# A change to a kernel

A Trainium2 kernel in raw Bass. Each change is traced through the code before it is run; then its result is given, and at the end why.

## The inputs

From the reference program:

~~~python
kernel_name = 'mk_prb_d1_jaxref_r8_7a0c65'
_drawn_inputs = setup_inputs
def setup_inputs(seed: int=0):
    np.random.seed(seed)
    _w = jnp.asarray
    def _L0_attn_setup():
        import jax, jax.numpy as jnp
        import numpy as np
        H = 16
        RMS_EPS = 1.1920928955078125e-07
        NORM_EPS = 1e-12
        def _rms_norm(t):
            ms = jnp.mean(t * t, axis=-1, keepdims=True)
            return t * jax.lax.rsqrt(ms + RMS_EPS)
        key = jax.random.key(seed)
        k1, k2, k3 = jax.random.split(key, 3)
        B, N, C = (2, 256, 128)
        x = jax.random.normal(k1, (B, N, C), dtype=jnp.float32)
        w_qkv = jax.random.normal(k2, (3 * C, C), dtype=jnp.float32) * C ** (-0.5)
        w_proj = jax.random.normal(k3, (C, C), dtype=jnp.float32) * C ** (-0.5)
        return {'x': x, 'w_qkv': w_qkv, 'w_proj': w_proj}
    _L0_attn_in = _L0_attn_setup()
    def _L0_ffn_setup():
        import jax, jax.numpy as jnp
        import numpy as np
        B, M, D = (4, 256, 128)
        N, P = (64, 32)
        key = jax.random.key(seed)
        k1, k2, k3, k4 = jax.random.split(key, 4)
        x = jax.random.normal(k1, (B, M, D), dtype=jnp.float32)
        phi = jax.random.normal(k2, (D, N, P), dtype=jnp.float32) * (1.0 / np.sqrt(D))
        W = jax.random.normal(k3, (N, D, D), dtype=jnp.float32) * (1.0 / np.sqrt(D))
        b = jax.random.normal(k4, (N, D), dtype=jnp.float32) * 0.01
        return {'x': x, 'phi': phi, 'W': W, 'b': b}
    _L0_ffn_in = _L0_ffn_setup()
    _d = {'L0_attn_x': _L0_attn_in['x'], 'L0_attn_w_qkv': _L0_attn_in['w_qkv'], 'L0_attn_w_proj': _L0_attn_in['w_proj'], 'L0_ffn_phi': _L0_ffn_in['phi'], 'L0_ffn_W': _L0_ffn_in['W'], 'L0_ffn_b': _L0_ffn_in['b']}
    _x0 = _d['L0_attn_x']
    _d['L0_attn_x'] = jax.random.normal(jax.random.fold_in(jax.random.key(seed), 1), (8, 512, 128), dtype=_x0.dtype)
    del _x0
    return _d
def setup_inputs(seed=0):
    import zlib
    import numpy as np
    out = dict(_drawn_inputs(seed))
    spreads = {}
    factors = {'L0_ffn_b': 45.998}
    for name, (base, spread) in spreads.items():
        noise = np.random.default_rng([zlib.crc32(name.encode()), seed]).standard_normal(out[name].shape)
        drawn = base * np.exp(spread * noise) if base else spread * noise
        out[name] = jnp.asarray(drawn.astype(out[name].dtype))
    for name, factor in factors.items():
        out[name] = (out[name] * factor).astype(out[name].dtype)
    return out
~~~

## The kernel

This version passes the check below. Parts that the changes do not touch are left out, as marked.

~~~python
from contextlib import ExitStack
import concourse.bass as bass
from concourse import mybir
F32 = mybir.dt.float32
F32R = mybir.dt.float32r
F16 = mybir.dt.float16
I32 = mybir.dt.int32
BF16 = mybir.dt.bfloat16
ALU = mybir.AluOpType
ACT = mybir.ActivationFunctionType
AX = mybir.AxisListType
P = 128
NB, NT, C = 8, 512, 128
H, DH = 16, 8
NE, NP = 64, 32
S = NE * NP
TT = NT // P
SW = 256
NS = S // SW
SUB = SW // P
EC = SW // NP
HG = 4
NHG = H // HG
PAD = 32
VC = DH + 1
VW = (H - 1) * VC + PAD + 1
NU = NHG * TT
# ... lines 28 to 30 left out
SCALE = DH ** -0.5
RSQRT_GUESS = float(0x5F3759DF)
assert NU == NB * SUB and NS == NB and EC * NE // EC == NE
LOGITS = (3, 3, 3, 3, 2, 2)
FFN2_FROM = len(LOGITS)
assert sum(LOGITS) == NU and FFN2_FROM + NB <= NU
ROW_SUMS = (0, 0, 0, 3, 3, 3, 4, 4, 4, 4, 4, 3)
# ... lines 38 to 44 stand in the diff
        return range(0)
    start, mid = sum(counts[:u]), sum(counts[:u]) + (counts[u] + 1) // 2
    return range(mid, start + counts[u]) if half else range(start, mid)
class Signal:
    def __init__(self, ctx, nc, name, per, first=0, by=1):
        self.sem = ctx.enter_context(nc.semaphore(name))
        self.per, self.first, self.by = per, first, by
    def at(self, k, n):
        return (k - self.first) * (self.per * self.by) + n * self.by
def later(k):
    return not isinstance(k, int) or k > 0
def program(nc, x, w_qkv, w_proj, phi, W, b, out):
    ctx = ExitStack()
    with ctx:
        def sb(name, shape, dt=F32):
            return ctx.enter_context(nc.sbuf_tensor(name, shape, dt))
        def sig(name, per, first=0, by=1):
            return Signal(ctx, nc, name, per, first, by)
        xn = sb("xn", [P, NB * TT, C])
        xnT_h = sb("xnT_h", [P, NB * NT], F32R)
        xnT_l = sb("xnT_l", [P, NB * NT], F32R)
        D = sb("D", [P, TT, NB, SW])
        acc = sb("acc", [P, NB, TT, C])
        phi_raw = sb("phi_raw", [P, SW])
        phi1_h, phi1_l = sb("phi1_h", [P, SW], F32R), sb("phi1_l", [P, SW], F32R)
        phi2_h, phi2_l = sb("phi2_h", [P, SW], F32R), sb("phi2_l", [P, SW], F32R)
        W_sb = sb("W_sb", [P, EC, C])
        bias_sb = sb("bias_sb", [P, SUB, C])
        slots_sb = sb("slots_sb", [P, 2, 2, SW])
# ... lines 74 to 80 stand in the diff
        neg_rest = sb("neg_rest", [P, 2, TT, NB])
        neg_parts = sb("neg_parts", [P, TT, 3, NB], BF16)
        negT = sb("negT", [TT * 3 * NB, P], BF16)
        neg_rows = sb("neg_rows", [3 * NB, NT], BF16)
# ... lines 85 to 92 left out
        ab = sb("ab", [P, 2, TT, NB])
# ... lines 94 to 100 left out
        qkv = sb("qkv", [P, TT, 3 * C])
# ... lines 102 to 106 left out
        stackT = sb("stackT", [P, 2, NHG, NT], F16)
        V1 = sb("V1", [P, TT, VW])
        probs = sb("probs", [P, 4, 2, NT])
# ... lines 110 to 114 left out
        AO = work[:, 0]
        AOT = yT_sb[:, 0]
        x_attn = sb("x_attn", [P, TT, C])
        ln_sum = sb("ln_sum", [P, NB, TT])
        ln_neg_mean = sb("ln_neg_mean", [P, NB, TT])
        ln_var = sb("ln_var", [P, NB, TT])
        ln_rstd = sb("ln_rstd", [P, NB, TT])
        def bank(name):
            return ctx.enter_context(nc.psum_tensor(name, [P, 512], F32))
# ... lines 124 to 132 stand in the diff
        phi_in = sig("phi_in", 1, by=16)
        W_in = sig("W_in", 1, by=16)
        bias_in = sig("bias_in", SUB, by=16)
        xb_in = sig("xb_in", 2, 1, by=16)
        xa_in = sig("xa_in", 1, by=16)
        neg_in = sig("neg_in", TT, by=16)
        xa_out = sig("xa_out", 1, by=16)
        xa_back = sig("xa_back", 1, by=16)
        stored = sig("stored", NB, by=16)
        consts, picks = sig("consts", CONSTS), sig("picks", 3)
        p_sum, p_mean, p_sq = sig("p_sum", NB), sig("p_mean", NB), sig("p_sq", NB * TT)
        p_eps, p_rstd, p_xn = sig("p_eps", NB), sig("p_rstd", NB), sig("p_xn", NB * TT)
        p_T, p_Th, p_Tl = sig("p_T", NB), sig("p_Th", NB), sig("p_Tl", NB)
        p_wT, p_wh, p_wl = sig("p_wT", 2), sig("p_wh", 2), sig("p_wl", 1)
        qkv_ready, logits_ready, stackT_ready = sig("qkv_ready", TT), sig("logits_ready", NU), sig("stackT_ready", 4)
        scores_ready, pv_done, yT_ready = sig("scores_ready", 2 * NU), sig("pv_done", NU), sig("yT_ready", NHG)
# ... lines 149 to 171 stand in the diff
        wp_stage = probs[:, 0, 1, 0:C]
        x_tiles = x.rearrange("b (t p) c -> p b t c", p=P)
        out_tiles = out.rearrange("b (t p) c -> p b t c", p=P)
        phi_v = phi.rearrange("d n s -> d (n s)")
        W_v = W.rearrange("n d e -> d n e")
        V_in = qkv[:, :, 2 * C:3 * C].rearrange("p t (h d) -> p t h d", h=H)
        V_v = V1[:, :, 0:H * VC].rearrange("p t (h d) -> p t h d", h=H)[:, :, :, 0:DH]
        def per_head(t):
            return t.rearrange("p (t h) -> p t h", t=TT).unsqueeze(3).to_broadcast([P, TT, H, DH])
        block = ctx.enter_context(nc.Block())
        @block.sync
        def _(sp):
# ... lines 184 to 187 left out
            def load_xb(k):
                if later(k - 1):
                    sp.wait_ge(qkv_ready.sem, qkv_ready.at(k - 1, TT))
                for dst, src in ((xb_h, xnT_h), (xb_l, xnT_l)):
                    sp.dma_start(dst[:].bitcast(F32), src[:, bass.ds(k * NT, NT)].bitcast(F32)).then_inc(xb_in.sem, 16)
            def stage(k, phi_ahead, xb_ahead):
# ... lines 194 to 196 left out
                if later(k):
                    sp.wait_ge(y_out.sem, y_out.at(k - 1, 4))
# ... lines 199 to 230 left out
            sp.wait_ge(slots_ready.sem, slots_ready.at(NS - 1, 4))
            sp.wait_ge(xa_out.sem, xa_out.at(NS - 1, 1))
            sp.dma_start(x_stage, out_tiles).then_inc(xa_back.sem, 16)
            for n in range(NB):
                sp.wait_ge(fin_add.sem, fin_add.at(0, n + 1))
                sp.dma_start(out_tiles[:, n], acc[:, n]).then_inc(stored.sem, 16)
            sp.wait_ge(stored.sem, NB * 16)
        @block.tensor
        def _(pe):
            def halves(dst, parts, start=True, stop=True):
                for n, (st, mv) in enumerate(parts):
                    last = nc.tensor.matmul(dst, st, mv, start=start and n == 0, stop=stop and n == len(parts) - 1)
                return last
            def qkv_products(k, t):
                if t == 0 and later(k):
                    pe.wait_ge(xb_in.sem, xb_in.at(k, 2))
                if t > 0:
                    pe.wait_ge(qkv_out.sem, qkv_out.at(k, t))
                src = (xb_h, xb_l) if later(k) else (xnT_h, xnT_l)
                h, l = src[0][:, t * P:(t + 1) * P], src[1][:, t * P:(t + 1) * P]
                halves(M0[:, 0:3 * C], ((h, wq_h[:]), (h, wq_l[:]), (l, wq_h[:]))).then_inc(qkv_ready.sem, 1)
            def logits(k, i):
                t, pr = divmod(i, NB // 2)
# ... lines 254 to 260 stand in the diff
                    last = halves(L[i % 2][:, n * SW:(n + 1) * SW],
                                  ((h, phi1_h[:]), (h, phi1_l[:]), (l, phi1_h[:])))
                last.then_inc(logits_ready.sem, 1)
            def stack_transposes(k, g):
                which, pair = divmod(g, 2)
                if g % 2 == 0:
                    pe.wait_ge(stack_out.sem, stack_out.at(k, which + 1))
                if g > 0:
                    pe.wait_ge(stackT_out.sem, stackT_out.at(k, g))
                for n in range(2):
# ... lines 271 to 287 stand in the diff
                hg, kt = divmod(u, TT)
                pe.wait_ge(probs_out.sem, probs_out.at(k, 2 * u + 2))
                if u == 0:
                    pe.wait_ge(V_out.sem, V_out.at(k, 1))
                if u == 0 and later(k):
                    pe.wait_ge(y_out.sem, y_out.at(k - 1, 3))
                if kt == 0 and hg > 0:
                    pe.wait_ge(yT_out.sem, yT_out.at(k, hg))
                for j in range(HG):
                    at = (hg * HG + j) * VC
                    last = nc.tensor.matmul(pvb[PAD * j:PAD * (j + 1), :], V1[:, kt, at:at + PAD],
                                            probs[:, (2 * u + j // 2) % 4, j % 2, :],
                                            start=kt == 0, stop=kt == TT - 1)
                last.then_inc(pv_done.sem, 1)
            def yT_back(k, hg):
                pe.wait_ge(yT_out.sem, yT_out.at(k, hg + 1))
                if hg > 0:
                    pe.wait_ge(Y_out.sem, Y_out.at(k, hg))
                for t in range(TT):
                    last = nc.tensor.transpose(M0[:, t * P:(t + 1) * P], yT_sb[:, hg % 2, t * P:(t + 1) * P], ident[:])
                last.then_inc(yT_ready.sem, 1)
            def logits_T(k, v):
# ... lines 310 to 327 stand in the diff
                                 start=u == 0, stop=u == SUB - 1).then_inc(o_done.sem, 1)
# ... lines 329 to 335 stand in the diff
                    pe.wait_ge(negT_out.sem, negT_out.at(k, 1))
                for t in range(TT):
# ... lines 338 to 347 stand in the diff
                    pe.wait_ge(disp_out.sem, disp_out.at(k, TT))
# ... lines 349 to 355 stand in the diff
                    for t in range(TT):
                        last = nc.tensor.matmul(L[pr % 2][:, n * SW:(n + 1) * SW], xn[:, (2 * pr + n) * TT + t, :],
                                                D[:, t, 2 * pr + n, :], start=t == 0, stop=t == TT - 1)
                last.then_inc(slots_ready.sem, 1)
            def experts(k, pr, ffn2):
                pe.wait_ge(slots_out.sem, slots_out.at(k, pr + 1))
                if pr == 0:
# ... lines 363 to 369 stand in the diff
                    pe.wait_ge(y_out.sem, y_out.at(k, pr - 1))
                for n in range(2):
                    for u in range(SUB):
                        for j in range(P // NP):
                            at = u * P + j * NP
                            last = nc.tensor.matmul(
                                y_bank[pr % 2][j * NP:(j + 1) * NP, (n * SUB + u) * C:(n * SUB + u + 1) * C],
                                slots_sb[:, pr % 2, n, at:at + NP], W_sb[:, u * (P // NP) + j, :], start=True, stop=True)
                last.then_inc(y_ready.sem, 1)
            def attention_transposes(k):
                pe.wait_ge(AO_out.sem, AO_out.at(k, 1))
                for t in range(TT):
                    last = nc.tensor.transpose(M0[:, t * P:(t + 1) * P], AO[:, t, :], ident[:])
                last.then_inc(aoT_ready.sem, 1)
            def project(k):
                pe.wait_ge(AOT_out.sem, AOT_out.at(k, 1))
                for t in range(TT):
                    last = nc.tensor.matmul(M0[:, t * C:(t + 1) * C], AOT[:, t * P:(t + 1) * P], wp[:], start=True, stop=True)
                last.then_inc(proj_ready.sem, 1)
# ... lines 389 to 393 left out
            def stage(k, ffn2, ahead):
                pe.wait_ge(stackT_out.sem, stackT_out.at(k, 4))
# ... lines 396 to 441 left out
            for r in range(3):
                last = nc.tensor.transpose(M0[:, r * P:(r + 1) * P], w_stage[:, r, :], ident[:])
            last.then_inc(p_wT.sem, 1)
            nc.tensor.transpose(M1[:, 0:P], wp_stage, ident[:]).then_inc(p_wT.sem, 1)
            for n in range(NB):
# ... lines 447 to 449 left out
                for t in range(TT):
                    last = nc.tensor.transpose(L[n % 2][:, t * P:(t + 1) * P], xn[:, n * TT + t, :], ident[:])
# ... lines 452 to 473 left out
        def _(act):
            def copy(dst, src):
                return nc.scalar.activation(dst, src, ACT.Copy)
            def row_sum(k, at):
                t, n = divmod(at, NB)
                if n == 0:
                    act.wait_ge(nmax_out.sem, nmax_out.at(k, t + 1))
                if at == 0 and later(k):
                    act.wait_ge(Zrun_out.sem, Zrun_out.at(k - 1, 3))
                if at >= 4:
                    act.wait_ge(Z_out.sem, Z_out.at(k, at - 3))
                nc.scalar.activation(dump[:, at % 4, :], D[:, t, n, :], ACT.Exp, bias=neg_max[:, t, n:n + 1],
                                     accum_out=Z[:, t, n:n + 1]).then_inc(Z_out.sem, 1)
            def qkv_copy(k, t):
                act.wait_ge(qkv_ready.sem, qkv_ready.at(k, t + 1))
                copy(qkv[:, t, :], M0[:, 0:3 * C]).then_inc(qkv_out.sem, 1)
# ... lines 490 to 496 stand in the diff
                part = slice(half * NB // 2, (half + 1) * NB // 2)
                nc.scalar.activation(D[:, t, part], D[:, t, part], ACT.Exp).then_inc(E_out.sem, 1)
            def probabilities(k, pair):
# ... lines 500 to 516 stand in the diff
                    act.wait_ge(yT_ready.sem, yT_ready.at(k, hg - 1))
                copy(yT_sb[:, hg % 2, :], pvb[:]).then_inc(yT_out.sem, 1)
            def stage(k, ffn2, ahead):
                act.wait_ge(qkv_out.sem, qkv_out.at(k, TT))
                if later(k):
                    act.wait_ge(AO_out.sem, AO_out.at(k - 1, 1))
                copy(V_v, V_in).then_inc(V_out.sem, 1)
                for u in range(NU):
                    n = u - FFN2_FROM
# ... lines 526 to 532 stand in the diff
                            row_sum(k, at)
                        if u in DISPATCH_EXP:
# ... lines 535 to 547 stand in the diff
                    if pr >= 2:
                        act.wait_ge(y_ready.sem, y_ready.at(k, pr - 1))
                    copy(slots_sb[:, pr % 2].rearrange("p n s -> p (n s)"), L[pr % 2][:]).then_inc(slots_out.sem, 1)
                act.wait_ge(aoT_ready.sem, aoT_ready.at(k, 1))
                copy(AOT, M0[:]).then_inc(AOT_out.sem, 1)
                act.wait_ge(flash_out.sem, flash_out.at(k, 4))
                if ffn2:
                    act.wait_ge(accB_out.sem, accB_out.at(k, NB))
                nc.scalar.activation(ab[:], ab_log[:], ACT.Exp).then_inc(ab_out.sem, 1)
            act.wait_ge(p_wT.sem, p_wT.at(0, 1))
            copy(wq_h[:], M0[:, 0:3 * C]).then_inc(p_wh.sem, 1)
            act.wait_ge(p_wT.sem, p_wT.at(0, 2))
            copy(wp[:], M1[:, 0:C]).then_inc(p_wh.sem, 1)
            for n in range(NB + 3):
                if n >= 3:
                    m = n - 3
                    act.wait_ge(p_T.sem, p_T.at(0, m + 1))
                    copy(xnT_h[:, m * NT:(m + 1) * NT], L[m % 2][:]).then_inc(p_Th.sem, 1)
                    if 1 <= m < 1 + TT:
                        qkv_copy(0, m - 1)
                if n < NB:
                    act.wait_ge(p_mean.sem, p_mean.at(0, n + 1))
                    for t in range(TT):
# ... lines 571 to 573 left out
                        nc.scalar.activation(dump[:, at % 4, 0:C], x_stage[:, n, t, :], ACT.Square,
# ... lines 575 to 578 left out
            stage(0, False, True)
            with act.Fori(1, NS - 1) as k:
                stage(k, True, True)
# ... lines 582 to 591 stand in the diff
                if later(k - 1):
                    dve.wait_ge(lgT_ready.sem, lgT_ready.at(k - 1, NU))
                nc.vector.tensor_copy(phi2_h[:], phi1_h[:].bitcast(F32)).then_inc(phi2_out.sem, 1)
# ... lines 595 to 600 left out
            def mean_squares(k):
                dve.wait_ge(qkv_out.sem, qkv_out.at(k, TT))
                qk = qkv[:, :, 0:2 * C]
                sq = work[:].rearrange("p a t c -> p (a t c)").rearrange("p (t c) -> p t c", t=TT)
                nc.vector.tensor_tensor(sq, qk, qk, ALU.mult).then_inc(sq_out.sem, 1)
                dve.wait_ge(sq_out.sem, sq_out.at(k, 1))
                nc.vector.tensor_reduce(mean_sq[:], work[:].rearrange("p a t c -> p (a t c)").rearrange(
                    "p (g d) -> p g d", d=DH), axis=AX.X, op=ALU.add).then_inc(ms_out.sem, 1)
                dve.wait_ge(ms_out.sem, ms_out.at(k, 1))
                nc.vector.tensor_scalar(mean_sq[:], mean_sq[:], 1.0 / DH, RMS_EPS, ALU.mult, ALU.add).then_inc(ms_out.sem, 1)
            def inverse_rms(k):
                dve.wait_ge(ms_out.sem, ms_out.at(k, 2))
                nc.vector.tensor_scalar(rms[:].bitcast(I32), mean_sq[:].bitcast(I32), -0.5, RSQRT_GUESS,
                                        ALU.mult, ALU.add).then_inc(rms_out.sem, 1)
                dve.wait_ge(rms_out.sem, rms_out.at(k, 1))
                nc.vector.tensor_scalar(mean_sq[:], mean_sq[:], -0.5, None, ALU.mult).then_inc(rms_out.sem, 1)
                for n in range(3):
                    dve.wait_ge(rms_out.sem, rms_out.at(k, 3 * n + 2))
                    nc.vector.tensor_tensor(rms_step[:], rms[:], rms[:], ALU.mult).then_inc(rms_out.sem, 1)
                    dve.wait_ge(rms_out.sem, rms_out.at(k, 3 * n + 3))
                    nc.vector.tensor_tensor(rms_step[:], rms_step[:], mean_sq[:], ALU.mult).then_inc(rms_out.sem, 1)
                    dve.wait_ge(rms_out.sem, rms_out.at(k, 3 * n + 4))
                    nc.vector.scalar_tensor_tensor(out=rms[:], in0=rms_step[:], scalar=1.5, in1=rms[:],
                                                   op0=ALU.add, op1=ALU.mult).then_inc(rms_out.sem, 1)
            def split_stack(k, which):
                dve.wait_ge(normed_out.sem, normed_out.at(k, which + 1))
                src = work[:, which].rearrange("p t (h d) -> p (t h) d", d=DH).unsqueeze(2).to_broadcast([P, TT * H, 2, DH])
                hi = stack[:, which, :, 0:2, :] if which == 0 else stack[:, which, :, 0:4:2, :]
                lo = stack[:, which, :, 2:4, :] if which == 0 else stack[:, which, :, 1:4:2, :]
# ... lines 630 to 642 stand in the diff
                dve.wait_ge(parts_out.sem, parts_out.at(k, 1))
                nc.vector.tensor_tensor(neg_rest[:, 0], neg_max[:], neg_parts[:, :, 0, :], ALU.subtract).then_inc(parts_out.sem, 1)
                dve.wait_ge(parts_out.sem, parts_out.at(k, 2))
# ... lines 646 to 648 left out
                dve.wait_ge(parts_out.sem, parts_out.at(k, 4))
                nc.vector.tensor_copy(neg_parts[:, :, 2, :], neg_rest[:, 1]).then_inc(parts_out.sem, 1)
            def negT_copy(k):
# ... lines 652 to 672 stand in the diff
                                      M0[:].rearrange("p (t j r) -> p t j r", t=TT, j=HG)[:, :, :, 0:VC]).then_inc(Y_out.sem, 1)
            def v_norms(k):
                dve.wait_ge(vsq_out.sem, vsq_out.at(k, 1))
                nc.vector.tensor_reduce(vv[:], work[:, 0].rearrange("p t (h d) -> p (t h) d", d=DH),
                                        axis=AX.X, op=ALU.add).then_inc(vv_out.sem, 1)
# ... lines 678 to 681 left out
            def finish_attention(k):
                w0 = work[:, 0].rearrange("p t (h d) -> p t h d", d=DH)
                w1 = work[:, 1].rearrange("p t (h d) -> p t h d", d=DH)
                dve.wait_ge(Y_out.sem, Y_out.at(k, NHG))
                dve.wait_ge(vv_out.sem, vv_out.at(k, 3))
                nc.vector.tensor_tensor(w1, Y[:, :, :, 0:DH], V_v, ALU.mult).then_inc(post_out.sem, 1)
                nc.vector.reciprocal(inv_den[:].rearrange("p (t h) -> p t h", t=TT), Y[:, :, :, DH]).then_inc(post_out.sem, 1)
                dve.wait_ge(post_out.sem, post_out.at(k, 1))
                nc.vector.tensor_reduce(dots[:], work[:, 1].rearrange("p t (h d) -> p (t h) d", d=DH),
                                        axis=AX.X, op=ALU.add).then_inc(post_out.sem, 1)
                dve.wait_ge(post_out.sem, post_out.at(k, 3))
                nc.vector.tensor_tensor(dots[:], dots[:], vv[:], ALU.mult).then_inc(post_out.sem, 1)
                dve.wait_ge(post_out.sem, post_out.at(k, 4))
                nc.vector.tensor_tensor(w0, V_v, per_head(dots[:]), ALU.mult).then_inc(post_out.sem, 1)
# ... lines 696 to 698 left out
                nc.vector.tensor_tensor(AO.rearrange("p t (h d) -> p t h d", d=DH), w1, per_head(inv_den[:]),
                                        ALU.mult).then_inc(AO_out.sem, 1)
            def add_bias(k, pr):
                dve.wait_ge(y_ready.sem, y_ready.at(k, pr + 1))
                if pr == 0:
                    dve.wait_ge(bias_in.sem, bias_in.at(k, SUB))
                nc.vector.tensor_tensor(
                    y[:, 2 * pr:2 * pr + 2].rearrange("p n u e -> p n (u e)"),
                    y_bank[pr % 2][:].rearrange("p (n f) -> p n f", n=2),
                    bias_sb[:].rearrange("p u e -> p (u e)").unsqueeze(1).to_broadcast([P, 2, SUB * C]),
                    ALU.add).then_inc(y_out.sem, 1)
            def flash(k):
                nc.vector.tensor_tensor(m_new[:], m_run[:], row_max[:], ALU.max).then_inc(flash_out.sem, 1)
                dve.wait_ge(flash_out.sem, flash_out.at(k, 1))
                nc.vector.tensor_tensor(ab_log[:, 0], m_run[:], m_new[:], ALU.subtract).then_inc(flash_out.sem, 1)
                nc.vector.tensor_tensor(ab_log[:, 1], row_max[:], m_new[:], ALU.subtract).then_inc(flash_out.sem, 1)
                dve.wait_ge(flash_out.sem, flash_out.at(k, 2))
                nc.vector.tensor_copy(m_run[:], m_new[:]).then_inc(flash_out.sem, 1)
            def stackT_copy(k, g):
# ... lines 718 to 730 stand in the diff
                            mean_squares(k + 1)
                            inverse_rms(k + 1)
                    if u - 1 in DISPATCH_EXP:
# ... lines 734 to 741 stand in the diff
                    if u in (9, 13):
                        take_Y(k, u // TT - 1)
                    if u == 14:
# ... lines 745 to 747 left out
                        if ahead:
                            dve.wait_ge(phi2_out.sem, phi2_out.at(k + 1, 2))
                            dve.wait_ge(logits_ready.sem, logits_ready.at(k, NU))
                            split_phi(k + 1)
                take_Y(k, NHG - 1)
# ... lines 753 to 781 left out
            def lower_half(n):
                dve.wait_ge(p_Th.sem, p_Th.at(0, n + 1))
                nc.vector.tensor_tensor(xnT_l[:, n * NT:(n + 1) * NT], L[n % 2][:],
                                        xnT_h[:, n * NT:(n + 1) * NT].bitcast(F32), ALU.subtract).then_inc(p_Tl.sem, 1)
            for n in range(NB + 3):
# ... lines 787 to 792 left out
                if n == 1:
                    dve.wait_ge(p_wh.sem, p_wh.at(0, 1))
                    nc.vector.tensor_tensor(wq_l[:], M0[:, 0:3 * C], wq_h[:].bitcast(F32), ALU.subtract).then_inc(p_wl.sem, 1)
# ... lines 796 to 807 left out
            with dve.Fori(1, NS - 1) as k:
                stage(k, True, True)
            stage(NS - 1, True, False)
# ... lines 811 to 818 stand in the diff
        @block.gpsimd
        def _(gp):
            def identity(t, at):
                nc.gpsimd.memset(t[:], 0.0).then_inc(consts.sem, 1)
                gp.wait_ge(consts.sem, at)
                nc.gpsimd.affine_select(out=t[:], in_=t[:], compare_op=ALU.not_equal, fill=1.0, base=0,
                                        pattern=[[-1, P]], channel_multiplier=1).then_inc(consts.sem, 1)
# ... lines 826 to 837 stand in the diff
            def dispatch(k, t):
                gp.wait_ge(brec_out.sem, brec_out.at(k, t + 1))
                nc.gpsimd.tensor_tensor(D[:, t], D[:, t], over_batches[:, t, :].unsqueeze(1).to_broadcast([P, NB, SW]),
                                        ALU.mult).then_inc(disp_out.sem, 1)
            def normalise(k):
                gp.wait_ge(rms_out.sem, rms_out.at(k, 11))
                r = rms[:].rearrange("p (t a h) -> p t a h", t=TT, a=2)
                for which in range(2):
                    nc.gpsimd.tensor_tensor(
                        work[:, which].rearrange("p t (h d) -> p t h d", d=DH),
                        qkv[:, :, which * C:(which + 1) * C].rearrange("p t (h d) -> p t h d", d=DH),
                        r[:, :, which, :].unsqueeze(3).to_broadcast([P, TT, H, DH]), ALU.mult).then_inc(normed_out.sem, 1)
            def v_squares(k, ahead):
                if ahead:
                    gp.wait_ge(stack_out.sem, stack_out.at(k + 1, 2))
                gp.wait_ge(V_out.sem, V_out.at(k, 1))
# ... lines 854 to 889 stand in the diff
                gp.wait_ge(Zrun_out.sem, Zrun_out.at(k, 2))
                nc.gpsimd.tensor_tensor(Z_run[:], Z_run[:], Zs[:], ALU.add).then_inc(Zrun_out.sem, 1)
            identity(ident, 1)
            nc.gpsimd.memset(minus_half[:], -0.5).then_inc(consts.sem, 1)
            gp.wait_ge(consts.sem, 3)
            for n in range(NB):
                gp.wait_ge(p_eps.sem, p_eps.at(0, n + 1))
# ... lines 897 to 905 left out
                if n in (3, 4):
                    half = slice((n - 3) * NB // 2, (n - 2) * NB // 2)
                    nc.gpsimd.memset(acc[:, half], 0.0).then_inc(consts.sem, 1)
                if n == 5:
                    nc.gpsimd.memset(pick[:], 0.0).then_inc(picks.sem, 1)
                if 5 <= n:
                    q = n - 5
                    gp.wait_ge(picks.sem, picks.at(0, q + 1))
                    last = nc.gpsimd.affine_select(out=pick[:], in_=pick[:], compare_op=ALU.not_equal, fill=1.0, base=-NB * q,
                                                   pattern=[[-1, NB], [0, P]], channel_multiplier=1)
                    last.then_inc(picks.sem if q < 2 else consts.sem, 1)
            normalise(0)
            stage(0, False, True)
            with gp.Fori(1, NS - 1) as k:
                stage(k, True, True)
            stage(NS - 1, True, False)
            gp.wait_ge(ab_out.sem, ab_out.at(NS - 1, 1))
# ... lines 923 to 929 stand in the diff
                nc.gpsimd.tensor_tensor(acc[:, n], acc[:, n], x_stage[:, n], ALU.add).then_inc(fin_add.sem, 1)
_INS = ["L0_attn_x", "L0_attn_w_qkv", "L0_attn_w_proj", "L0_ffn_phi", "L0_ffn_W", "L0_ffn_b"]
def kernel(**inputs):
# ... lines 933 to 946 left out
~~~

## The check

Each version is built for the chip and then run in the instruction-level simulator with its race detector on. The run must end, and the outputs must be finite and agree with the reference within bounds. A version can fail by a data race, a semaphore race, a deadlock, NaN or inf, wrong values, a read of memory that it has not written, or a refusal by the build. The simulator fills memory that was never written with NaN and refuses most reads of bytes that still belong to an earlier tile.

## Change 1, to the kernel above

~~~diff
--- before.py
+++ after.py
@@ -38,7 +38,15 @@
 DISPATCH_EXP = {7: 0, 9: 1, 11: 2, 13: 3}
 NEG_STEP = FFN2_FROM + 2
 STACK_STEP = 10
+ON_VECTOR = (2, 8, 13, 15)
+WIDE_PAIRS = 2 * len(LOGITS)
 assert sum(ROW_SUMS) == TT * NB
+ROW_MAXIMA = {1: (0, 1), 2: (2,), 3: (3, 4), 4: (5,), 5: (6,), 6: (7,)}
+BATCH_MAXIMA = {2: 0, 3: 1, 4: 2, 6: 3}
+def copier(i):
+    return int(i in ON_VECTOR)
+def copies(engine, i):
+    return sum(copier(j) == engine for j in range(i + 1))
 CONSTS = 13
 def half_of(counts, u, half):
     if u >= len(counts):
@@ -74,7 +82,6 @@
         y = sb("y", [P, NB, SUB, C])
         E2 = sb("E2", [P, 4, NT])
         oT_sb = sb("oT_sb", [P, 2, NT])
-        o_scaled = sb("o_scaled", [P, TT, C])
         over_batches = sb("over_batches", [P, TT, SW])
         row_max = sb("row_max", [P, TT, NB])
         neg_max = sb("neg_max", [P, TT, NB])
@@ -124,9 +131,10 @@
         sc = ctx.enter_context(nc.psum_tensor("sc", [P, 2, 512], F32))
         pvb = bank("pvb")
         L = [bank("L0"), bank("L1")]
-        Fb = bank("Fb")
         M0 = bank("M0")
-        M1 = bank("M1")
+        alt = ctx.enter_context(nc.psum_tensor("alt", [P, 2, 512], F32))
+        Fb = alt[:, 0, :]
+        M1 = alt[:, 1, :]
         y_bank = [pvb, M1]
         x_in = [sig(f"x_in{n}", 1, by=16) for n in range(NB)]
         w_in = sig("w_in", 2, by=16)
@@ -149,23 +157,24 @@
         lgT_ready, o_done, oT_ready = sig("lgT_ready", NU, 1), sig("o_done", NU, 1), sig("oT_ready", NB, 1)
         negT_ready, slots_ready, y_ready = sig("negT_ready", 1), sig("slots_ready", 4), sig("y_ready", 4)
         aoT_ready, proj_ready = sig("aoT_ready", 1), sig("proj_ready", 1)
-        qkv_out, D_out, V_out = sig("qkv_out", TT), sig("D_out", NU), sig("V_out", 1)
+        qkv_out, V_out = sig("qkv_out", TT), sig("V_out", 1)
+        D_out = [sig("D_out_scalar", copies(0, NU)), sig("D_out_vector", copies(1, NU))]
         probs_out, Z_out, E_out = sig("probs_out", 2 * NU), sig("Z_out", TT * NB), sig("E_out", 2 * TT)
         E2_out, oT_out, yT_out = sig("E2_out", NU, 1), sig("oT_out", NB, 1), sig("yT_out", NHG)
         slots_out, AOT_out, ab_out = sig("slots_out", 4), sig("AOT_out", 1), sig("ab_out", 1)
         phi2_out, phi1h_out, phi1_out = sig("phi2_out", 2, 1), sig("phi1h_out", 1), sig("phi1_out", 1)
         sq_out, ms_out, half_out, stack_out = sig("sq_out", 1), sig("ms_out", 2), sig("half_out", 2), sig("stack_out", 2)
-        rmax_out, bmax_out, nmax_out = sig("rmax_out", TT), sig("bmax_out", TT), sig("nmax_out", TT)
+        rmax_out, bmax_out, nmax_out = sig("rmax_out", 2 * TT), sig("bmax_out", TT), sig("nmax_out", TT)
         rms_out = sig("rms_out", 11)
         parts_out, negT_out = sig("parts_out", 5), sig("negT_out", 1)
         bsum_out, brec_out = sig("bsum_out", TT), sig("brec_out", TT)
-        stackT_out, Y_out, scaled_out = sig("stackT_out", 4), sig("Y_out", NHG), sig("scaled_out", NB, 1)
+        stackT_out, Y_out, accB_out = sig("stackT_out", 4), sig("Y_out", NHG), sig("accB_out", NB, 1)
         vv_out, post_out, AO_out = sig("vv_out", 3), sig("post_out", 6), sig("AO_out", 1)
         y_out, xa_sum, flash_out = sig("y_out", 4), sig("xa_sum", 1), sig("flash_out", 4)
         fin_rz, fin_mul = sig("fin_rz", 1), sig("fin_mul", NB)
         normed_out, vsq_out = sig("normed_out", 2), sig("vsq_out", 1)
         sub_out, disp_out = sig("sub_out", TT), sig("disp_out", TT)
-        accA_out, accB_out, Zrun_out = sig("accA_out", NB, 1), sig("accB_out", NB, 1), sig("Zrun_out", 3)
+        accA_out, Zrun_out = sig("accA_out", NB, 1), sig("Zrun_out", 3)
         fin_add = sig("fin_add", NB)
         x_stage = D[:, 0:2].rearrange("p a b s -> p (a b s)").rearrange("p (b t c) -> p b t c", b=NB, t=TT)
         w_stage = probs[:, 0, 0, 0:3 * C].rearrange("p (r c) -> p r c", r=3)
@@ -254,7 +263,8 @@
                 if i == 0:
                     pe.wait_ge(phi1_out.sem, phi1_out.at(k, 1))
                 if i >= 2:
-                    pe.wait_ge(D_out.sem, D_out.at(k, i - 1))
+                    out_by = D_out[copier(i - 2)]
+                    pe.wait_ge(out_by.sem, out_by.at(k, copies(copier(i - 2), i - 2)))
                 for n in range(2):
                     at = (2 * pr + n) * NT + t * P
                     h, l = xnT_h[:, at:at + P], xnT_l[:, at:at + P]
@@ -271,17 +281,21 @@
                     for t in range(TT):
                         at = t * H + (2 * pair + n) * HG
                         last = nc.tensor.transpose(
-                            Fb[:].bitcast(F16)[:, (n * TT + t) * P:(n * TT + t + 1) * P],
+                            Fb.bitcast(F16)[:, (n * TT + t) * P:(n * TT + t + 1) * P],
                             stack[:, which, at:at + HG].rearrange("p h f d -> p (h f d)"), ident16[:])
                 last.then_inc(stackT_ready.sem, 1)
             def scores(k, pair):
                 u, half = divmod(pair, 2)
                 hg, kt = divmod(u, TT)
-                if pair > 0:
-                    pe.wait_ge(probs_out.sem, probs_out.at(k, pair))
+                bank = alt if pair < WIDE_PAIRS and pair % 2 else sc
+                if pair >= 2:
+                    since = 2 if pair < WIDE_PAIRS else 1
+                    pe.wait_ge(probs_out.sem, probs_out.at(k, pair + 1 - since))
+                if pair == 1 and later(k):
+                    pe.wait_ge(y_out.sem, y_out.at(k - 1, 4))
                 for n in range(2):
                     r = PAD * (2 * half + n)
-                    last = nc.tensor.matmul(sc[:, n, :], stackT[r:r + PAD, 1, hg, kt * P:(kt + 1) * P],
+                    last = nc.tensor.matmul(bank[:, n, :], stackT[r:r + PAD, 1, hg, kt * P:(kt + 1) * P],
                                             stackT[r:r + PAD, 0, hg, :], start=True, stop=True)
                 last.then_inc(scores_ready.sem, 1)
             def pv(k, u):
@@ -310,18 +324,21 @@
                 n, u = divmod(v, SUB)
                 if v == 0:
                     pe.wait_ge(phi2_out.sem, phi2_out.at(k, 2))
+                    if k is not NS:
+                        pe.wait_ge(probs_out.sem, probs_out.at(k, WIDE_PAIRS))
                     pe.wait_ge(neg_in.sem, neg_in.at(k - 1, TT))
                     pe.wait_ge(y_out.sem, y_out.at(k - 1, 4))
                 else:
                     pe.wait_ge(E2_out.sem, E2_out.at(k, v))
                 s, m = slice(u * P, (u + 1) * P), slice(n * NT, (n + 1) * NT)
-                halves(Fb[:], ((phi2_h[:, s], xnT_h[:, m]), (phi2_h[:, s], xnT_l[:, m]),
+                halves(Fb, ((phi2_h[:, s], xnT_h[:, m]), (phi2_h[:, s], xnT_l[:, m]),
                                (phi2_l[:, s], xnT_h[:, m]), (pick[:, n, :], neg_rows[:]))).then_inc(lgT_ready.sem, 1)
             def combine(k, v, attn):
                 n, u = divmod(v, SUB)
                 pe.wait_ge(E2_out.sem, E2_out.at(k, v + 1))
                 if n < 2 and u == 0 and attn:
-                    pe.wait_ge(D_out.sem, D_out.at(k, NU))
+                    for e in range(2):
+                        pe.wait_ge(D_out[e].sem, D_out[e].at(k, copies(e, NU)))
                 if n >= 2 and u == 0:
                     pe.wait_ge(oT_out.sem, oT_out.at(k, n - 1))
                 nc.tensor.matmul(L[n % 2][:], y[:, n, u, :], E2[:, v % 4, :],
@@ -329,7 +346,7 @@
             def oT_back(k, n):
                 pe.wait_ge(oT_out.sem, oT_out.at(k, n + 1))
                 if n >= 1:
-                    pe.wait_ge(scaled_out.sem, scaled_out.at(k, n))
+                    pe.wait_ge(accB_out.sem, accB_out.at(k, n))
                 elif k is NS:
                     pe.wait_ge(y_out.sem, y_out.at(k - 1, 4))
                 else:
@@ -338,10 +355,8 @@
                     last = nc.tensor.transpose(M1[:, t * P:(t + 1) * P], oT_sb[:, n % 2, t * P:(t + 1) * P], ident[:])
                 last.then_inc(oT_ready.sem, 1)
             def neg_transpose(k):
-                if later(k):
-                    pe.wait_ge(y_out.sem, y_out.at(k - 1, 4))
                 pe.wait_ge(parts_out.sem, parts_out.at(k, 5))
-                nc.tensor.transpose(M1[:].bitcast(BF16)[0:TT * 3 * NB, 0:P],
+                nc.tensor.transpose(M1.bitcast(BF16)[0:TT * 3 * NB, 0:P],
                                     neg_parts[:].rearrange("p t a b -> p (t a b)"), identb[:]).then_inc(negT_ready.sem, 1)
             def slots(k, pr, ffn2):
                 if pr == 0:
@@ -349,7 +364,8 @@
                 if pr < 2 and ffn2:
                     pe.wait_ge(oT_out.sem, oT_out.at(k, NB - 1 + pr))
                 if pr < 2:
-                    pe.wait_ge(D_out.sem, D_out.at(k, NU))
+                    for e in range(2):
+                        pe.wait_ge(D_out[e].sem, D_out[e].at(k, copies(e, NU)))
                 else:
                     pe.wait_ge(slots_out.sem, slots_out.at(k, pr - 1))
                 for n in range(2):
@@ -363,7 +379,7 @@
                     pe.wait_ge(W_in.sem, W_in.at(k, 1))
                     pe.wait_ge(yT_out.sem, yT_out.at(k, NHG))
                 if pr == 1 and ffn2:
-                    pe.wait_ge(scaled_out.sem, scaled_out.at(k, NB))
+                    pe.wait_ge(accB_out.sem, accB_out.at(k, NB))
                 if pr == 1 and not ffn2:
                     pe.wait_ge(negT_out.sem, negT_out.at(k, 1))
                 if pr >= 2:
@@ -490,7 +506,7 @@
             def logits_copy(k, i):
                 t, pr = divmod(i, NB // 2)
                 act.wait_ge(logits_ready.sem, logits_ready.at(k, i + 1))
-                copy(D[:, t, 2 * pr:2 * pr + 2, :].rearrange("p b s -> p (b s)"), L[i % 2][:]).then_inc(D_out.sem, 1)
+                copy(D[:, t, 2 * pr:2 * pr + 2, :].rearrange("p b s -> p (b s)"), L[i % 2][:]).then_inc(D_out[0].sem, 1)
             def dispatch_exp(k, t, half):
                 if half == 0:
                     act.wait_ge(sub_out.sem, sub_out.at(k, t + 1))
@@ -500,17 +516,12 @@
                 act.wait_ge(scores_ready.sem, scores_ready.at(k, pair + 1))
                 if pair >= 4:
                     act.wait_ge(pv_done.sem, pv_done.at(k, pair // 2 - 1))
-                nc.scalar.activation(probs[:, pair % 4], sc[:], ACT.Exp, scale=SCALE).then_inc(probs_out.sem, 1)
+                nc.scalar.activation(probs[:, pair % 4], (alt if pair < WIDE_PAIRS and pair % 2 else sc)[:], ACT.Exp, scale=SCALE).then_inc(probs_out.sem, 1)
             def combine_exp(k, v):
                 act.wait_ge(lgT_ready.sem, lgT_ready.at(k, v + 1))
                 if v >= 4:
                     act.wait_ge(o_done.sem, o_done.at(k, v - 3))
-                nc.scalar.activation(E2[:, v % 4, :], Fb[:], ACT.Exp).then_inc(E2_out.sem, 1)
-            def oT_copy(k, n):
-                act.wait_ge(o_done.sem, o_done.at(k, SUB * (n + 1)))
-                if n >= 2:
-                    act.wait_ge(oT_ready.sem, oT_ready.at(k, n - 1))
-                copy(oT_sb[:, n % 2, :], L[n % 2][:]).then_inc(oT_out.sem, 1)
+                nc.scalar.activation(E2[:, v % 4, :], Fb, ACT.Exp).then_inc(E2_out.sem, 1)
             def yT_copy(k, hg):
                 act.wait_ge(pv_done.sem, pv_done.at(k, TT * (hg + 1)))
                 if hg >= 2:
@@ -526,7 +537,8 @@
                     for half in range(2):
                         probabilities(k, 2 * u + half)
                         for i in half_of(LOGITS, u, half):
-                            logits_copy(k, i)
+                            if copier(i) == 0:
+                                logits_copy(k, i)
                         if ffn2 and 0 <= n < NB:
                             combine_exp(k, SUB * n + half)
                         for at in half_of(ROW_SUMS, u, half):
@@ -535,13 +547,6 @@
                             dispatch_exp(k, DISPATCH_EXP[u], half)
                         if half == 0 and u % TT == 0 and u >= TT:
                             yT_copy(k, u // TT - 1)
-                    if ahead and 1 <= u <= TT:
-                        if u == 1:
-                            act.wait_ge(V_out.sem, V_out.at(k, 1))
-                            act.wait_ge(normed_out.sem, normed_out.at(k, 2))
-                        qkv_copy(k + 1, u - 1)
-                    if ffn2 and 1 <= n <= NB:
-                        oT_copy(k, n - 1)
                 yT_copy(k, NHG - 1)
                 for pr in range(4):
                     act.wait_ge(slots_ready.sem, slots_ready.at(k, pr + 1))
@@ -582,10 +587,7 @@
             stage(NS - 1, True, False)
             for n in range(NB):
                 combine_exp(NS, SUB * n)
-                if n >= 1:
-                    oT_copy(NS, n - 1)
                 combine_exp(NS, SUB * n + 1)
-            oT_copy(NS, NB - 1)
         @block.vector
         def _(dve):
             def keep_phi(k):
@@ -630,13 +632,30 @@
                 nc.vector.tensor_copy(hi, src).then_inc(half_out.sem, 1)
                 dve.wait_ge(half_out.sem, half_out.at(k, which + 1))
                 nc.vector.tensor_tensor(lo, src, hi, ALU.subtract).then_inc(stack_out.sem, 1)
-            def maxima(k, t):
-                dve.wait_ge(D_out.sem, D_out.at(k, 4 * (t + 1)))
-                nc.vector.tensor_reduce(row_max[:, t, :], D[:, t], axis=AX.X, op=ALU.max).then_inc(rmax_out.sem, 1)
+            def qkv_copy(k, t):
+                if t == 0:
+                    dve.wait_ge(V_out.sem, V_out.at(k - 1, 1))
+                    dve.wait_ge(normed_out.sem, normed_out.at(k - 1, 2))
+                dve.wait_ge(qkv_ready.sem, qkv_ready.at(k, t + 1))
+                nc.vector.tensor_copy(qkv[:, t, :], M0[:, 0:3 * C]).then_inc(qkv_out.sem, 1)
+            def logits_copy(k, i):
+                t, pr = divmod(i, NB // 2)
+                dve.wait_ge(logits_ready.sem, logits_ready.at(k, i + 1))
+                nc.vector.tensor_copy(D[:, t, 2 * pr:2 * pr + 2, :].rearrange("p b s -> p (b s)"),
+                                      L[i % 2][:]).then_inc(D_out[1].sem, 1)
+            def row_maxima(k, h):
+                t, half = divmod(h, 2)
+                for e in range(2):
+                    if copies(e, 2 * h + 1):
+                        dve.wait_ge(D_out[e].sem, D_out[e].at(k, copies(e, 2 * h + 1)))
+                part = slice(half * NB // 2, (half + 1) * NB // 2)
+                nc.vector.tensor_reduce(row_max[:, t, part], D[:, t, part], axis=AX.X, op=ALU.max).then_inc(rmax_out.sem, 1)
+                if half == 1:
+                    dve.wait_ge(rmax_out.sem, rmax_out.at(k, h + 1))
+                    nc.vector.tensor_scalar(neg_max[:, t, :], row_max[:, t, :], -1.0, None, ALU.mult).then_inc(nmax_out.sem, 1)
+            def batch_maxima(k, t):
                 nc.vector.tensor_reduce(over_batches[:, t, :], D[:, t].rearrange("p b s -> p s b"),
                                         axis=AX.X, op=ALU.max).then_inc(bmax_out.sem, 1)
-                dve.wait_ge(rmax_out.sem, rmax_out.at(k, t + 1))
-                nc.vector.tensor_scalar(neg_max[:, t, :], row_max[:, t, :], -1.0, None, ALU.mult).then_inc(nmax_out.sem, 1)
             def neg_in_parts(k):
                 dve.wait_ge(nmax_out.sem, nmax_out.at(k, TT))
                 nc.vector.tensor_copy(neg_parts[:, :, 0, :], neg_max[:]).then_inc(parts_out.sem, 1)
@@ -652,21 +671,26 @@
                 dve.wait_ge(negT_ready.sem, negT_ready.at(k, 1))
                 if later(k):
                     dve.wait_ge(neg_in.sem, neg_in.at(k - 1, TT))
-                nc.vector.tensor_copy(negT[:], M1[:].bitcast(BF16)[0:TT * 3 * NB, 0:P]).then_inc(negT_out.sem, 1)
+                nc.vector.tensor_copy(negT[:], M1.bitcast(BF16)[0:TT * 3 * NB, 0:P]).then_inc(negT_out.sem, 1)
             def batch_sums(k, t):
                 dve.wait_ge(E_out.sem, E_out.at(k, 2 * t + 2))
                 nc.vector.tensor_reduce(over_batches[:, t, :], D[:, t].rearrange("p b s -> p s b"),
                                         axis=AX.X, op=ALU.add).then_inc(bsum_out.sem, 1)
                 dve.wait_ge(bsum_out.sem, bsum_out.at(k, t + 1))
                 nc.vector.reciprocal(over_batches[:, t, :], over_batches[:, t, :]).then_inc(brec_out.sem, 1)
-            def scale_out(k, n):
+            def oT_copy(k, n):
+                dve.wait_ge(o_done.sem, o_done.at(k, SUB * (n + 1)))
+                if n >= 2:
+                    dve.wait_ge(oT_ready.sem, oT_ready.at(k, n - 1))
+                nc.vector.tensor_copy(oT_sb[:, n % 2, :], L[n % 2][:]).then_inc(oT_out.sem, 1)
+            def accumulate(k, n):
                 dve.wait_ge(oT_ready.sem, oT_ready.at(k, n + 1))
-                if n == 0:
-                    dve.wait_ge(ab_out.sem, ab_out.at(k - 1, 1))
-                else:
-                    dve.wait_ge(accB_out.sem, accB_out.at(k, n))
-                nc.vector.tensor_tensor(o_scaled[:], M1[:].rearrange("p (t c) -> p t c", t=TT),
-                                        ab[:, 1, :, n:n + 1].to_broadcast([P, TT, C]), ALU.mult).then_inc(scaled_out.sem, 1)
+                dve.wait_ge(accA_out.sem, accA_out.at(k, n + 1))
+                for t in range(TT):
+                    last = nc.vector.scalar_tensor_tensor(out=acc[:, n, t, :], in0=M1[:, t * P:(t + 1) * P],
+                                                          scalar=ab[:, 1, t, n:n + 1], in1=acc[:, n, t, :],
+                                                          op0=ALU.mult, op1=ALU.add)
+                last.then_inc(accB_out.sem, 1)
             def take_Y(k, hg):
                 dve.wait_ge(yT_ready.sem, yT_ready.at(k, hg + 1))
                 nc.vector.tensor_copy(Y[:, :, hg * HG:(hg + 1) * HG, :],
@@ -718,13 +742,20 @@
                 which, pair = divmod(g, 2)
                 dve.wait_ge(stackT_ready.sem, stackT_ready.at(k, g + 1))
                 nc.vector.tensor_copy(stackT[:, which, 2 * pair:2 * pair + 2, :].rearrange("p n m -> p (n m)"),
-                                      Fb[:].bitcast(F16)).then_inc(stackT_out.sem, 1)
+                                      Fb.bitcast(F16)).then_inc(stackT_out.sem, 1)
             def stage(k, ffn2, ahead):
-                for u in range(1, NU):
+                for u in range(NU):
                     n = u - FFN2_FROM
-                    if u in (1, 2, 3, 5):
-                        maxima(k, (1, 2, 3, 5).index(u))
-                    if u == 5:
+                    for h in ROW_MAXIMA.get(u, ()):
+                        row_maxima(k, h)
+                    if u in BATCH_MAXIMA:
+                        batch_maxima(k, BATCH_MAXIMA[u])
+                    for i in range(sum(LOGITS[:u]), sum(LOGITS[:u + 1])):
+                        if copier(i) == 1:
+                            logits_copy(k, i)
+                    if ahead and 1 <= u <= TT:
+                        qkv_copy(k + 1, u - 1)
+                    if u == 6:
                         neg_in_parts(k)
                         take_Y(k, 0)
                         if ahead:
@@ -734,8 +765,10 @@
                         batch_sums(k, DISPATCH_EXP[u - 1])
                     if u == NEG_STEP:
                         negT_copy(k)
+                    if ffn2 and 1 <= n <= NB:
+                        oT_copy(k, n - 1)
                     if ffn2 and n >= 2:
-                        scale_out(k, n - 2)
+                        accumulate(k, n - 2)
                     if u == STACK_STEP and ahead:
                         split_stack(k + 1, 0)
                         split_stack(k + 1, 1)
@@ -811,8 +844,11 @@
             dve.wait_ge(Zrun_out.sem, Zrun_out.at(NS - 1, 3))
             nc.vector.reciprocal(Z_run[:], Z_run[:]).then_inc(fin_rz.sem, 1)
             dve.wait_ge(fin_rz.sem, fin_rz.at(0, 1))
+            oT_copy(NS, 0)
             for n in range(NB):
-                scale_out(NS, n)
+                if n + 1 < NB:
+                    oT_copy(NS, n + 1)
+                accumulate(NS, n)
                 dve.wait_ge(accB_out.sem, accB_out.at(NS, n + 1))
                 nc.vector.tensor_tensor(acc[:, n], acc[:, n], Z_run[:, :, n:n + 1].to_broadcast([P, TT, C]),
                                         ALU.mult).then_inc(fin_mul.sem, 1)
@@ -826,12 +862,9 @@
             def scale_acc(k, n):
                 nc.gpsimd.tensor_tensor(acc[:, n], acc[:, n], ab[:, 0, :, n:n + 1].to_broadcast([P, TT, C]),
                                         ALU.mult).then_inc(accA_out.sem, 1)
-            def add_acc(k, n):
-                gp.wait_ge(scaled_out.sem, scaled_out.at(k, n + 1))
-                gp.wait_ge(accA_out.sem, accA_out.at(k, n + 1))
-                nc.gpsimd.tensor_tensor(acc[:, n], acc[:, n], o_scaled[:], ALU.add).then_inc(accB_out.sem, 1)
             def subtract_max(k, t):
                 gp.wait_ge(Z_out.sem, Z_out.at(k, NB * (t + 1)))
+                gp.wait_ge(rmax_out.sem, rmax_out.at(k, 2 * t + 2))
                 gp.wait_ge(bmax_out.sem, bmax_out.at(k, t + 1))
                 nc.gpsimd.tensor_tensor(D[:, t], D[:, t], over_batches[:, t, :].unsqueeze(1).to_broadcast([P, NB, SW]),
                                         ALU.subtract).then_inc(sub_out.sem, 1)
@@ -854,36 +887,23 @@
                 nc.gpsimd.tensor_tensor(work[:, 0].rearrange("p t (h d) -> p t h d", d=DH), V_v, V_v, ALU.mult).then_inc(vsq_out.sem, 1)
             def stage(k, ffn2, ahead):
                 subtract_max(k, 0)
+                subtract_max(k, 1)
                 if ffn2:
                     gp.wait_ge(ab_out.sem, ab_out.at(k - 1, 1))
                     for n in range(4):
                         scale_acc(k, n)
+                dispatch(k, 0)
                 if ahead:
                     normalise(k + 1)
-                subtract_max(k, 1)
+                subtract_max(k, 2)
+                dispatch(k, 1)
                 if ffn2:
                     for n in range(4, NB):
                         scale_acc(k, n)
-                dispatch(k, 0)
-                if ffn2:
-                    add_acc(k, 0)
-                subtract_max(k, 2)
-                if ffn2:
-                    add_acc(k, 1)
-                dispatch(k, 1)
-                if ffn2:
-                    add_acc(k, 2)
-                    add_acc(k, 3)
                 subtract_max(k, 3)
                 v_squares(k, ahead)
                 dispatch(k, 2)
-                if ffn2:
-                    add_acc(k, 4)
-                    add_acc(k, 5)
                 dispatch(k, 3)
-                if ffn2:
-                    add_acc(k, 6)
-                    add_acc(k, 7)
                 gp.wait_ge(ab_out.sem, ab_out.at(k, 1))
                 nc.gpsimd.tensor_tensor(Zs[:], Z[:], ab[:, 1], ALU.mult).then_inc(Zrun_out.sem, 1)
                 nc.gpsimd.tensor_tensor(Z_run[:], Z_run[:], ab[:, 0], ALU.mult).then_inc(Zrun_out.sem, 1)
@@ -923,7 +943,6 @@
             for n in range(NB):
                 scale_acc(NS, n)
             for n in range(NB):
-                add_acc(NS, n)
                 if n == 0:
                     gp.wait_ge(xa_back.sem, xa_back.at(0, 1))
                 gp.wait_ge(fin_mul.sem, fin_mul.at(0, n + 1))
~~~

### Trace

1. The diff, hunk by hunk.
 - Constants: `ON_VECTOR = (2, 8, 13, 15)`, `WIDE_PAIRS` = 12, `ROW_MAXIMA`, `BATCH_MAXIMA`, and the functions `copier` and `copies`.
 - SBUF: `o_scaled` is removed.
 - PSUM: `Fb` and `M1` become the halves of a two-bank `alt`.
 - Semaphores: `D_out` becomes two signals, `rmax_out` has 2*TT per stage, `scaled_out` goes, and `accB_out` moves to Vector.
 - PE: waits of `logits`, `scores`, `logits_T`, `combine`, `oT_back`, `neg_transpose`, `slots`, `experts`.
 - Scalar: it keeps some logits copies and loses `qkv_copy` in the stage and `oT_copy`.
 - Vector: it gains `qkv_copy`, some logits copies, split maxima, `oT_copy` and `accumulate`.
 - GpSimd: it loses `add_acc`, and `subtract_max` and `dispatch` are reordered.

2. PSUM space. `sc` has 2 banks, `pvb` 1, `L` 2, `M0` 1, `alt` 2, for a total of 8. The Trainium skill's PSUM page gives 8 banks of 2 KiB, so this fits. `Fb` and `M1` are now access patterns of [P, 512], and `Fb.bitcast(F16)` gives 1024 columns, enough for n*TT+t+1 = 8 blocks of 128. SBUF shrinks.

3. Does an odd wide pair collide with other users of `alt`?
 - Pair 1 waits `y_out.at(k - 1, 4)`, which covers the previous reads of `M1` by `add_bias`. The stage begins with `pe.wait_ge(stackT_out.sem, stackT_out.at(k, 4))`, which covers the Fb read by `stackT_copy`.
 - Pair 3 waits probs_out 2, and pair 1 is the second increment, so the bank is drained. Pair 11 waits 10, pair 9 being the tenth. Pair 12 waits 12 and uses `sc`.
 - `logits_T` v = 0 waits probs_out 12, so pair 11 has been read.
 - `neg_transpose` lost its y_out wait, but pair 1 waits the same count earlier on PE if it is issued earlier. Its place in the PE stage is left out, so its order against pair 11 rests on unseen lines.

4. Logits copies by engine, with LOGITS (3,3,3,3,2,2), so i runs 0 to 15. Vector takes 2, 8, 13, 15: four copies. Scalar takes the other twelve. Each increments `D_out[1].sem` or `D_out[0].sem` once.
 - `logits` i = 2 waits copies(0, 0) = 1 on scalar.
 - i = 4 waits copies(1, 2) = 1 on vector.
 - i = 10 waits copies(1, 8) = 2.
 - i = 15 waits copies(1, 13) = 3.
 The function counts `range(i + 1)`, so its argument is an inclusive index, and these waits are right.

5. `row_maxima`, whose argument is 2*h + 1.
 - h = 0 waits copies(0, 1) = 2, and copies(1, 1) = 0 is skipped.
 - h = 1 waits 3 on scalar and 1 on vector. Copy 2 is issued by Vector at u = 0, before this at u = 1.
 - h = 4 at u = 3 needs copy 8, which Vector issued at u = 2.
 - h = 6 at u = 5 needs copy 13, issued at u = 4.
 - h = 7 at u = 6 needs 12 on scalar and 4 on vector, with copy 15 issued at u = 5.
 All of these can be met. The batch maxima at u = 2, 3, 4, 6 follow the row maxima of both halves of their t, so D is complete there.

6. The remaining uses take `copies(e, NU)` with NU = NHG*TT = 4*4 = 16. Is that the stage's count? `range(17)` runs j from 0 to 16. `copier(16)` is `int(16 in ON_VECTOR)` = 0, so j = 16 counts as a scalar copy that does not exist. copies(0, 16) = 17 - 4 = 13, and copies(1, 16) = 4. The vector signal is right. The scalar signal has `per` = 13 against 12 increments in a stage.

7. Could a thirteenth scalar increment exist? The only printed increment of `D_out[0]` is in the scalar `logits_copy`, called by `for i in half_of(LOGITS, u, half)` under `if copier(i) == 0`. `half_of` splits the counts into start..mid and mid..end, and gives nothing for u >= 6, so each i occurs once. The assert `sum(LOGITS) == NU` fixes 16 calls before the filter, and 12 after. A left-out line using `D_out.sem` would not survive `D_out` turning into a list, so no unchanged line supplies one. The count is 12.

8. The consequence in stage 0, where `ffn2` is False and `combine` is not reached. `slots(0, 0, False)` has `if pr < 2: for e in range(2): pe.wait_ge(D_out[e].sem, D_out[e].at(k, copies(e, NU)))`. For e = 0 the value is 0*13 + 13 = 13. The semaphore stops at 12, so PE stops there.

9. Could stage 1's first copy lift it to 13? That needs `logits(1, 0)` issued by PE, whose queue keeps matmuls in program order, and a Scalar engine past `act.wait_ge(slots_ready.sem, slots_ready.at(k, pr + 1))` in stage 0. `slots_ready` comes from the last matmul of the very `slots` call that waits. Scalar waits for PE, PE waits for Scalar's next stage: a closed cycle, on every schedule.

10. GpSimd and Vector in stage 0, for an earlier stop. `dispatch(0, 0)` needs `brec_out` from Vector at u = 8, after the scalar exponentials of u = 7. `normalise(1)` follows, and Vector needs it only at `STACK_STEP` = 10. `subtract_max(0, 2)` comes before Scalar's u = 11. Row sums for t = 2 end at at = 23, inside u = 9 (cumulative 25). No earlier cycle appears.

11. `accumulate`: in0 `M1` in PSUM, in1 `acc` in SBUF, and a [P, 1] scalar from `ab`, so there is one PSUM tensor input, which the Trainium skill's PSUM page permits. It waits `accA_out.at(k, n + 1)`, and `oT_back` waits `accB_out` before overwriting M1. The first four `scale_acc` of GpSimd precede `dispatch(k, 0)`. Nothing opens here.

12. `M0` after `qkv_copy` moved to Vector. `yT_back(k, 0)` shows only a wait on `yT_out`, which Scalar raises without depending on Vector's `qkv_copy(k + 1, 3)` at Vector u = 4. Whether PE waits `qkv_out.at(k + 1, TT)` first lies in left-out lines of the PE stage. This is a possible race, undecided by the printed lines.

13. Ranking. The certain fault is the wait for 13 scalar copies where only 12 occur, met at the first `slots` of stage 0 whatever the schedule. The M0 order is only possible, and would come earlier if it were real. The forecast is a hang.

Verdict before the run: it deadlocks (chance of passing: 3 in 100).

### Result

The version deadlocked.

~~~text
DeadlockException: Deadlock detected!
simulate(): machine quiescent with 11 timeline(s) still parked — deadlock:
  Core 0: ACT waits for PE, PE waits for ACT.
  The program has branches, so an instruction said to be still to come may never run.
  Core 0: ACT is stuck at I-2771 (Activation, kernel.py:492): slots_ready (Sem142) is 0 and must be >= 1. PE I-659 (Matmult, kernel.py:373) would add 1, but comes 8 instructions after I-651, where PE is stuck; 11 more instructions would add to it.
  Core 0: PE is stuck at I-651 (EventSemaphore, just before kernel.py:373): D_out_scalar (Sem148) is 12 and must be >= 13. ACT I-2807 (Activation, kernel.py:492) would add 1, but comes 16 instructions after I-2771, where ACT is stuck; 23 more instructions would add to it.
  Core 0: DVE is stuck at I-3822 (TensorCopy, kernel.py:696): yT_ready (Sem137) is 3 and must be >= 4. PE I-665 (Matmult, kernel.py:321) would add 1, but comes 13 instructions after I-651, where PE is stuck; 8 more instructions would add to it.
  Core 0: SP is stuck at I-
~~~

## Trying a fix

Steps 6 to 9 of the trace found this fault: PE stands at `D_out_scalar`, 12 against 13, and ACT at `slots_ready`, 0 against 1. The repair must count copies 0 to 15, so `copies(e, NU - 1)` goes into the signals, `slots` and the same slip in `combine`.

~~~diff
--- before.py
+++ after.py
@@ -159,5 +159,5 @@
         aoT_ready, proj_ready = sig("aoT_ready", 1), sig("proj_ready", 1)
         qkv_out, V_out = sig("qkv_out", TT), sig("V_out", 1)
-        D_out = [sig("D_out_scalar", copies(0, NU)), sig("D_out_vector", copies(1, NU))]
+        D_out = [sig("D_out_scalar", copies(0, NU - 1)), sig("D_out_vector", copies(1, NU - 1))]
         probs_out, Z_out, E_out = sig("probs_out", 2 * NU), sig("Z_out", TT * NB), sig("E_out", 2 * TT)
         E2_out, oT_out, yT_out = sig("E2_out", NU, 1), sig("oT_out", NB, 1), sig("yT_out", NHG)
@@ -339,5 +339,5 @@
                 if n < 2 and u == 0 and attn:
                     for e in range(2):
-                        pe.wait_ge(D_out[e].sem, D_out[e].at(k, copies(e, NU)))
+                        pe.wait_ge(D_out[e].sem, D_out[e].at(k, copies(e, NU - 1)))
                 if n >= 2 and u == 0:
                     pe.wait_ge(oT_out.sem, oT_out.at(k, n - 1))
@@ -366,5 +366,5 @@
                 if pr < 2:
                     for e in range(2):
-                        pe.wait_ge(D_out[e].sem, D_out[e].at(k, copies(e, NU)))
+                        pe.wait_ge(D_out[e].sem, D_out[e].at(k, copies(e, NU - 1)))
                 else:
                     pe.wait_ge(slots_out.sem, slots_out.at(k, pr - 1))
~~~

`range(NU)` gives 12 scalar and 4 vector copies, which equal the increments of a stage, so both the stage base and the full-stage waits can be met in every iteration. No memory total changes. The risk is a fault in a later stage, which the stop in stage 0 hid, such as the order there on `M0` between `qkv_copy` and `yT_back`, or on `alt` before `neg_transpose`; both rest on left-out lines. A pass is more likely than not. Chance of passing: 80 in 100.

The patched version passed the check.

The run confirms that the check passes once the scalar total is 12; the patched version was not run on a chip. The patch cures the fault and gives up no printed overlap or part of the change. For the vector signal `NU - 1` changes nothing, since the count is 4 either way. No hunk was tested alone. The forecast's worries about `M0` and `alt` were guesses at left-out lines, and no failure showed there.

## Why change 1 failed

The rule is arithmetic in the code: a wait must not ask for more increments than can precede it. Before the change `sig("D_out", NU)` and `D_out.at(k, NU)` took NU as a length, and one engine made all NU copies, so length and increments agreed. `copies` takes an inclusive index instead. A chip would hang too, since the Trainium skill's page on debugging hangs names unsatisfiable semaphore waits as a cause; not run.

The trace in hindsight. The forecast of a deadlock was right. Steps 6, 8 and 9 decided it, and they hold. Step 7's remark on unseen lines was an inference, confirmed by the count of 12. Step 3 on `neg_transpose` and step 12 on `M0` rested on left-out PE lines. The failing run stopped in stage 0 and settled neither for the later stages, but the patched version carries both pieces of code unchanged and passed the simulator's race detector; that settles nothing about a chip.

To carry over. When one semaphore is split between two engines by a counting helper, evaluate the helper at its end-of-stage argument and compare each engine's total with the increments its loop really makes, minding whether the argument is an inclusive index or a length.
